# A change to a kernel

A Trainium2 kernel in raw Bass. Each change is traced through the code before it is run; then its result is given, and at the end why.

## The inputs

The reference program's inputs, by name, type and shape:

~~~text
x: float32 [3125, 256]
src: int32 [50000]
dst: int32 [50000]
edge_weight: float32 [50000]
L0_gnn_weight1: float32 [64, 256]
L0_gnn_weight2: float32 [64, 256]
L0_gnn_gamma: float32 [256]
L0_gnn_beta: float32 [256]
L0_ffn_W_gat: float32 [256, 16]
L0_ffn_att_src: float32 [4, 4]
L0_ffn_att_dst: float32 [4, 4]
L0_ffn_b_gat: float32 [16]
L0_ffn_ln_gamma: float32 [16]
L0_ffn_ln_beta: float32 [16]
L0_ffn_W1: float32 [4, 256, 512]
L0_ffn_b1: float32 [4, 512]
L0_ffn_W2: float32 [4, 512, 256]
L0_ffn_b2: float32 [4, 256]
L0_ffn_edge_index: int32 [2, 32768]
L1_gnn_W_qkv: float32 [256, 768]
L1_gnn_b_qkv: float32 [768]
L1_gnn_W_out: float32 [256, 256]
L1_gnn_b_out: float32 [256]
L1_ffn_gate_w: float32 [256, 16]
L1_ffn_gate_b: float32 [16]
L1_ffn_w1: float32 [16, 256, 512]
L1_ffn_b1: float32 [16, 512]
L1_ffn_w2: float32 [16, 512, 256]
L1_ffn_b2: float32 [16, 256]
L1_ffn_gamma: float32 [256]
L1_ffn_beta: float32 [256]
~~~

## The kernel

This version passes the check below. Parts that the changes do not touch are left out, as marked.

~~~python
from contextlib import ExitStack
import concourse.bass as bass
from concourse import mybir
F32 = mybir.dt.float32
BF16 = mybir.dt.bfloat16
I32 = mybir.dt.int32
F16 = mybir.dt.float16
ALU = mybir.AluOpType
ACT = mybir.ActivationFunctionType
AX = mybir.AxisListType.X
P = 128
N = 3125
# ... lines 13 to 32 left out
GI = 16
NGI = NI // GI
IU = 112
NU = 4 * IU
NGU = NU // GI
# ... lines 38 to 54 left out
class Count:
    def __init__(self, eng, sem):
        self.eng, self.sem, self.base, self.n, self.start = eng, sem, 0, 0, 0
# ... lines 58 to 60 left out
    def wait(self):
        if not (isinstance(self.base, int) and self.base + self.n == 0):
# ... lines 63 to 66 left out
    def at(self, i, per):
        if isinstance(i, int) and i == 0:
# ... lines 69 to 73 left out
def loop(eng, trips, body, first=0, aligned=False):
    body(first)
    if trips > first + 1:
        if aligned:
            eng.addr_align(FETCH, max_nops=0)
        with eng.Fori(first + 1, trips) as i:
            body(i)
def zero(i):
    return isinstance(i, int) and i == 0
def row(tile, t):
    return tile[:, bass.ds(t, 1), :].rearrange("p a d -> p (a d)")
def table_rows(tab):
    return tab.rearrange("(t p) f -> p t f", p=P)
def kernel_body(nc, x, src, dst, edge_weight, g0_w1, g0_w2, g0_gamma, g0_beta, f0_wgat,
# ... lines 88 to 108 left out
        def sem(name):
            own_sems.append(nc.alloc_semaphore(name=name + tag))
            return own_sems[-1]
# ... lines 112 to 115 left out
    def hold(eng, sem, value):
        if isinstance(value, int):
            eng.wait_ge(sem, value)
        else:
            name = str(eng.engine)
            if name not in ticks:
                ticks[name] = top.enter_context(nc.semaphore("tick_" + name.split(".")[-1]))
            eng.wait_ge(sem, value)
            eng.sem_inc(ticks[name], 1)
    with top:
# ... lines 126 to 138 left out
        pen_tab = dram("pen_tab", [NGU, P, PW])
        gate_tab = dram("gate_tab", [NGU, 2 * 8 * (GI + 1)])
# ... lines 141 to 174 left out
        def gnn0_phase(srcI, dlI, wI, tile_row, key_rows, nbrU, dlN, tile_u, goal_rows, zeros, XN, xn_table, edges, H, gam, bet,
                       keyC, lo, hi, carried, first, endrow, none_row, firstrow, pay_out, key_out, keep, pen, cont):
            ctx, sb, ps, sem = phase()
            with ctx:
# ... lines 179 to 207 left out
                squared = sem("squared")
# ... lines 209 to 268 left out
                ready, chain, built, ranked, weighed, b_done, b_out, expanded, rows_out, placed = (
                    sem(n) for n in ("ready", "chain", "built", "ranked", "weighed", "b_done", "b_out", "expanded", "rows_out", "placed"))
# ... lines 271 to 285 left out
                hots, gridded, totals, runs, stepped, shifted, lows, lows_turned, lows_made, lows_out = (
                    sem(n) for n in ("hots", "gridded", "totals", "runs", "stepped", "shifted", "lows", "lows_turned", "lows_made", "lows_out"))
                minus = {(1, 0), (2, 0), (3, 0), (2, 1), (3, 2), (1, 3)}
                TRIPS = NGI // 2
# ... lines 290 to 292 left out
                with nc.Block() as block:
                    @block.sync
                    def _(sp):
                        def keys(m, s, z):
                            at = bass.ds(m * GI + z * (GI // KZ), GI // KZ)
                            sp.dma_start(kb[:, s, z * (GI // KZ):(z + 1) * (GI // KZ), :].rearrange("p i e -> p (i e)"),
                                         key_rows[at, :].rearrange("i e -> (i e)").partition_broadcast(P)).then_inc(kb_in[s], 16)
                        def sort_keys(k, s):
                            sp.dma_start(keyB[:, s, :, :].rearrange("p j e -> p (j e)"),
                                         sort_tabs[0][bass.ds(k * JS * P, JS * P)].partition_broadcast(P)).then_inc(keyB_in[s], 16)
                        def sort_lows(k, s):
                            sp.dma_start(lowB[:, s, :, :].rearrange("p j e -> p (j e)"),
                                         sort_tabs[1][bass.ds(k * JS * P, JS * P)].partition_broadcast(P)).then_inc(lowB_in[s], 16)
                        def ahead(b):
                            for s in range(2):
# ... lines 308 to 312 left out
                                if not isinstance(b, int):
# ... lines 314 to 368 left out
                        with sp.Fori(CT + 1, TRIPS) as b:
# ... lines 370 to 375 left out
                    def _(dve):
# ... lines 377 to 486 left out
                        cu, c = Count(dve, unit_chain), Count(dve, chain)
# ... lines 488 to 505 left out
                        def unit_goals():
# ... lines 507 to 516 left out
                            cu.seq(v.tensor_copy(nbrU[:, :], psN[:, 0:NU]))
# ... lines 518 to 520 left out
                        def build(k, s, nth):
                            cols = bass.ds(k * JS, JS)
# ... lines 523 to 525 left out
                            for u in range(JS):
                                v.tensor_scalar(onelo[:, s, u, :], iota_h[:, 0:P], lo[:, bass.ds(k * JS + u, 1)], None, ALU.is_equal)
                            v.tensor_tensor(onehi[:, s, :, :], iota_free[:, 0:NH].unsqueeze(1).broadcast_to([P, JS, NH]),
                                            hi[:, cols].unsqueeze(2).broadcast_to([P, JS, NH]), ALU.is_equal).then_inc(onesies, 1)
                        def choose(k, s):
# ... lines 531 to 542 left out
                            if not isinstance(k, int) or k >= 2:
                                hold(dve, gathered, k - 1)
                            for u in range(JS):
                                v.tensor_scalar(hot_row[:, s, u, :], iota_h[:, 0:P], part[:, 0, u:u + 1], None, ALU.is_equal)
                                ins = v.tensor_scalar(hot_col[:, s, u, :], iota_h[:, :], part[:, 1, u:u + 1], carried[:, bass.ds(k * JS + u, 1)],
                                                      ALU.is_equal, ALU.mult)
                            ins.then_inc(spots, 1)
                        def count_on(i, s):
                            m = 2 * i + s
                            c.inc(v.tensor_copy(keyS[:, :], keyC[:, bass.ds(m * JS, JS)]))
# ... lines 553 to 565 left out
                        def pairs(b, s):
# ... lines 567 to 569 left out
                            cols = bass.ds(m * GI, GI)
                            for u in range(GI):
                                at = bass.ds(m * GI + u, 1)
# ... lines 573 to 584 left out
                        def tally(n, s):
                            cols = bass.ds(n * JS, JS)
                            if not isinstance(n, int) or n >= 2:
                                hold(dve, tallied, n - 1)
                            for u in range(JS):
                                v.tensor_scalar(onelo[:, s, u, :], iota_h[:, 0:P], lo[:, bass.ds(n * JS + u, 1)], None, ALU.is_equal)
# ... lines 591 to 623 left out
                        loop(dve, CT, counting)
# ... lines 625 to 628 left out
                        def placing(b):
# ... lines 630 to 638 left out
                            if c.n < PER:
                                dve.sem_inc(chain, PER - c.n)
                                c.n = PER
                        loop(dve, TRIPS, placing, CT, aligned=True)
                        c.end(TRIPS - CT)
# ... lines 644 to 650 left out
                        dve.wait_ge(expanded, 2 * QB * TRIPS)
# ... lines 652 to 662 left out
                        dve.sem_inc(hots, 1)
# ... lines 664 to 684 left out
                    def _(pe):
# ... lines 686 to 736 left out
                        def look_up(k, s):
                            hold(pe, splits, k + 1)
                            if not isinstance(k, int) or k >= 1:
# ... lines 740 to 749 left out
                        def pairs(b, head, between):
                            def expand(q):
                                hold(pe, b_out, QB * b + q + 1)
                                for h in range(2):
# ... lines 754 to 756 left out
                                    for x in range(2):
                                        u = 2 * r + x
                                        t = pe.value_load(tile_row[0:1, bass.ds(U * b + u, 1)], min_val=0, max_val=NT - 1)
                                        ins = nc.tensor.matmul(psV[:, r % 2, x, :], Bs[:, q % 2, 2 * h + x, :], XN[:, bass.ds(t, 1), :].rearrange("p a d -> p (a d)"),
                                                               start=True, stop=True)
                                    ins.then_inc(expanded, 1)
# ... lines 763 to 795 left out
                        loop(pe, CT, lambda b: pairs(b, lambda b, s: None, batches))
# ... lines 797 to 811 left out
                        loop(pe, TRIPS, lambda b: pairs(b, earlier_blocks, this_block), CT)
# ... lines 813 to 817 left out
                        pe.wait_ge(hots, 1)
# ... lines 819 to 830 left out
                    def _(act):
                        def equals_of(m, s, nth, z):
                            hold(act, kb_in[s], 16 * KZ * nth)
                            for u in range(QT * z, QT * (z + 1)):
                                a.activation(same[:, s, u, :], kb[:, s, u, :], ACT.Square, bias=srcI[:, bass.ds(m * GI + u, 1)]).then_inc(squared, 1)
                            part_ = same[:, s, QT * z:QT * (z + 1), :]
                            hold(act, squared, QT * (QG * m + z + 1))
                            a.activation(part_, part_, ACT.Relu, bias=ones[:, 0:1], scale=-1.0).then_inc(built, 1)
                        def body(b):
                            def rows(q):
                                for h in range(2):
                                    r = 2 * q + h
                                    hold(act, expanded, 2 * QB * b + r + 1)
                                    for x in range(2):
                                        u = 2 * r + x
                                        if not zero(b) or u >= VR:
                                            hold(act, added[u % NTAB], 16 * (b * (U // NTAB) + u // NTAB - VR // NTAB + 1))
                                    a.copy(Vs[:, 2 * r % VR:2 * r % VR + 2, :], psV[:, r % 2, :, :]).then_inc(rows_out, 1)
                            for q in range(QB):
                                hold(act, b_done, QB * b + q + 1)
                                if not zero(b) or q >= 2:
                                    hold(act, expanded, 2 * (QB * b + q - 1))
                                a.copy(Bs[:, q % 2, :, :], psB[:, q % 2, :, :]).then_inc(b_out, 1)
                                if q:
                                    rows(q - 1)
                                for z in ((0,), (1,), (2, 3), ())[q % QG]:
                                    if q < QG:
                                        equals_of(2 * b + 1, 1, b + 1, z)
                                    elif not isinstance(b, int) or b < TRIPS - 1:
                                        equals_of(2 * b + 2, 0, b + 2, z)
                            rows(QB - 1)
# ... lines 862 to 878 left out
                        loop(act, TRIPS - 1, body)
                        body(TRIPS - 1)
                    @block.gpsimd
                    def _(pool):
# ... lines 883 to 888 left out
                        def body(b):
                            for s in range(2):
                                hold(pool, placed, 2 * b + s + 1)
                                for u in range(GI):
                                    j = s * GI + u
                                    k = j % NTAB
                                    hold(pool, rows_out, U // 2 * b + j // 2 + 1)
                                    if not zero(b) or j >= NTAB:
                                        hold(pool, added[k], 16 * (b * (U // NTAB) + j // NTAB))
                                    pool.indirect_dma_start(out=sum_tabs[k], out_offset=bass.IndirectOffsetOnAxis(ap=spot[:, s, u:u + 1], axis=0),
                                                            in_=Vs[:, j % VR, :], in_offset=None, compute_op=ALU.add).then_inc(added[k], 16)
                        loop(pool, TRIPS, body)
                        for k in range(NTAB):
                            pool.wait_ge(added[k], 16 * (NI // NTAB))
        def gnn0_dense(H, gam, bet, XNT, w_dram, PN, sink):
            ctx, sb, ps, sem = phase()
            with ctx:
# ... lines 906 to 919 left out
                chain, added, turned, columns, mm1, ev1, counted = (sem(n) for n in ("chain", "added", "turned", "columns", "mm1", "ev1", "counted"))
# ... lines 921 to 925 left out
                with nc.Block() as block:
# ... lines 927 to 938 left out
                    def _(dve):
                        c = Count(dve, chain)
# ... lines 941 to 1114 left out
        def gat_phase(HG, XNT, b1T, cont, endrow, G, tile_u):
# ... lines 1116 to 1121 left out
            with ctx:
# ... lines 1123 to 1126 left out
                att_in, nulled, zeroed, scored, tabled, moved = (sem(n) for n in ("att_in", "nulled", "zeroed", "scored", "tabled", "moved"))
# ... lines 1128 to 1148 left out
                args, exps, states, stored, chain = (sem(n) for n in ("args", "exps", "states", "stored", "chain"))
# ... lines 1150 to 1160 left out
                goals = scans[:, 0:NGU * PW].rearrange("p (g w) -> p g w", w=PW)
                pens = ST[:, 0:NJ2 - 1, :].rearrange("p j w -> p (j w)")[:, 0:NGU * PW].rearrange("p (g w) -> p g w", w=PW)
                least, start, ways = sb("least", [P, NGU]), sb("start", [P, NGU]), sb("ways", [P, 2, NGU])
                gates = hotL[0:NGU, 0, :, :].rearrange("p b e -> p (b e)")[:, 0:2 * 8 * (GI + 1)].rearrange("p (n h i) -> p n h i", n=2, h=8)
# ... lines 1165 to 1169 left out
                with nc.Block() as block:
                    @block.gpsimd
                    def _(pool):
                        pool.wait_ge(scored, 1)
# ... lines 1174 to 1194 left out
                    def _(dve):
                        c = Count(dve, chain)
# ... lines 1197 to 1221 left out
                        dve.sem_inc(scored, 1)
# ... lines 1223 to 1358 left out
                        for n in range(2):
                            c.inc(v.tensor_copy(gates[:, n, :, 1 - n:1 - n + GI].rearrange("g h i -> g i h"),
                                                psL[0:NGU, 0, n * P:(n + 1) * P].rearrange("g (i h) -> g i h", h=8)))
# ... lines 1362 to 1390 left out
                    def _(pe):
# ... lines 1392 to 1441 left out
                        def turn_ways():
                            pe.wait_ge(ways_s, 1)
                            pe.wait_ge(warg, 1)
                            for n in range(2):
                                ins = nc.tensor.transpose(psL[0:NGU, 0, n * P:(n + 1) * P], ways[:, n, :], ident[:, :])
# ... lines 1447 to 1500 left out
                    def _(sp):
# ... lines 1502 to 1518 left out
                        sp.wait_ge(scored, 1)
# ... lines 1520 to 1525 left out
                        for n in range(STEPS):
# ... lines 1527 to 1531 left out
                            if n == SPREAD_AT:
                                sp.wait_ge(states, 1)
                                for i in range(GI):
                                    sp.dma_start(goals[8 * i:8 * i + 8, :, :],
                                                 bass.AP(goal_rows.tensor, i * P, ((0, 8), (GI * P, NGU), (1, P + 2)))).then_inc(goals_in, 16)
# ... lines 1537 to 1733 left out
        def gate_phase(SC, E, G, chosen=None, weight=None):
            ctx, sb, ps, sem = phase()
            with ctx:
# ... lines 1737 to 1739 left out
                arg, exped, chain = sem("arg"), sem("exped"), sem("chain")
                with nc.Block() as block:
                    @block.vector
                    def _(dve):
                        c = Count(dve, chain)
# ... lines 1745 to 1777 left out
        def dispatch_phase(chosen, token_of, place_of, block_expert, b1T, room, W2r):
# ... lines 1779 to 1781 left out
            with ctx:
# ... lines 1783 to 1798 left out
                chain, marked, summed, hots, joined = (sem(n) for n in ("chain", "marked", "summed", "hots", "joined"))
# ... lines 1800 to 1803 left out
                with nc.Block() as block:
# ... lines 1805 to 1814 left out
                    def _(pe):
# ... lines 1816 to 1820 left out
                        for g in range(NG):
                            pe.wait_ge(hots, g + 1)
# ... lines 1823 to 1827 left out
                    def _(dve):
                        c = Count(dve, chain)
# ... lines 1830 to 1865 left out
                        for g in range(NG):
# ... lines 1867 to 1873 left out
                            dve.sem_inc(hots, 1)
# ... lines 1875 to 1885 left out
        def sparse_experts_phase(block_expert, token_of, place_of, W1r, W2r, b1T, room):
# ... lines 1887 to 1889 left out
            with ctx:
# ... lines 1891 to 1903 left out
                def after(eng, sem_, value):
                    if not isinstance(value, int) or value > 0:
                        hold(eng, sem_, value)
                def there(k):
                    return not isinstance(k, int) or k < KB
                with nc.Block() as block:
# ... lines 1910 to 1930 left out
                    def _(pe):
# ... lines 1932 to 1945 left out
                        def down(k, s):
                            e = pe.value_load(block_expert[0:1, bass.ds(k, 1)], min_val=0, max_val=E3 - 1)
                            hold(pe, acted, k + 1)
                            after(pe, rows_read, k - 1)
                            for f in range(FC3):
                                ins = nc.tensor.matmul(psY[:, s % 2, 0:D], hT[:, s % 2, f, :], W2r[:, f, bass.ds(e, 1), :].rearrange("p a d -> p (a d)"),
# ... lines 1952 to 1957 left out
                        def body(i):
                            for s in range(S):
                                k = S * i + s
                                if there(k + 1):
                                    up(k + 1, (s + 1) % S)
                                if there(k + 2):
                                    turn(k + 2, (s + 2) % S, i if s + 2 < S else i + 1)
                                down(k, s)
                        loop(pe, PASSES - 1, body)
                        body(PASSES - 1)
                    @block.scalar
                    def _(act):
                        def relu(k, s):
                            e = act.value_load(block_expert[0:1, bass.ds(k, 1)], min_val=0, max_val=E3 - 1)
                            hold(act, hidden, k + 1)
                            after(act, rows_out, k - 1)
                            for f in range(FC3):
                                ins = a.activation(hT[:, s % 2, f, :], psH[:, s % 2, f * P:(f + 1) * P], ACT.Relu, bias=b1T[:, bass.ds(e * FC3 + f, 1)])
                            ins.then_inc(acted, 1)
                        relu(0, 0)
                        def body(i):
                            for s in range(S):
                                if there(S * i + s + 1):
                                    relu(S * i + s + 1, (s + 1) % S)
                        loop(act, PASSES - 1, body)
                        body(PASSES - 1)
                    @block.vector
                    def _(dve):
                        def first_weights(k, s):
                            e = dve.value_load(block_expert[0:1, bass.ds(k, 1)], min_val=0, max_val=E3 - 1)
                            after(dve, hidden, k - 1)
                            v.tensor_copy(w1c[:, s % 2, :, :], W1r[:, :, bass.ds(e, 1), :].rearrange("p c a f -> p c (a f)")).then_inc(w1_copied, 1)
# ... lines 1990 to 2003 left out
                        def body(i):
                            for s in range(S):
                                k = S * i + s
                                if there(k + 2):
                                    first_weights(k + 2, (s + 2) % S)
                                    spread(k + 2, (s + 2) % S)
                                e = dve.value_load(block_expert[0:1, bass.ds(k, 1)], min_val=0, max_val=E3 - 1)
                                hold(dve, rows_out, k + 1)
                                if not zero(i):
                                    hold(dve, y_out[s], 16 * i)
                                v.tensor_tensor(yb[:, s, :], psY[:, s % 2, 0:D], b2s[:, bass.ds(e, 1), :].rearrange("p a d -> p (a d)"), ALU.add).then_inc(rows_read, 1)
                        loop(dve, PASSES - 1, body)
                        body(PASSES - 1)
# ... lines 2017 to 2038 left out
                                sp.dma_start(gam[:, :], f1_gamma.partition_broadcast(P)).then_inc(p_in, 16)
                        sp.wait_ge(blanked, 3)
                        sp.dma_start(Y[0:TAIL_ROWS, END, :], xn_tab[END * P:N, :]).then_inc(rows_in[NG - 1], 16)
                        for n in range(2):
                            sp.dma_start(chosen_y[0:TAIL_ROWS, n, END, :], y_tab[n * NP + END * P:n * NP + N, :]).then_inc(rows_in[NG - 1], 16)
                        for g in range(NG):
                            sp.wait_ge(summed, g + 1)
                            t0, t1 = g * GT, min((g + 1) * GT, END)
                            sp.dma_start(table_rows(out[t0 * P:t1 * P, :]), X[:, t0:t1, :]).then_inc(out_stored, 16)
                        sp.dma_start(out[END * P:N, :], X[0:TAIL_ROWS, END, :]).then_inc(out_stored, 16)
                        sp.wait_ge(out_stored, 16 * (NG + 1))
                    @block.vector
                    def _(dve):
                        v.memset(Y[:, END, :], 0.0).then_inc(blanked, 1)
                        for n in range(2):
                            v.memset(chosen_y[:, n, END, :], 0.0).then_inc(blanked, 1)
                        def mix(g):
                            dve.wait_ge(rows_in[g], 16 * 3 * (1 + (g == NG - 1)))
                            for n in range(2):
                                for t in tiles(g):
                                    if n:
                                        dve.wait_ge(mixed, 2 * g * GT + t % GT + 1)
                                    v.scalar_tensor_tensor(Y[:, t, :], chosen_y[:, n, t, :], weight[:, n, t:t + 1], Y[:, t, :], ALU.mult, ALU.add).then_inc(mixed, 1)
                            for t in tiles(g):
                                dve.wait_ge(mixed, 2 * g * GT + GT + t % GT + 1)
                                v.bn_stats(st[:, t, :], Y[:, t, :]).then_inc(row_st, 1)
                            for t in tiles(g):
                                dve.wait_ge(row_st, t + 1)
                                v.bn_aggr(mv[:, t, :], st[:, t, :]).then_inc(stats, 1)
                        def scale(g):
                            dve.wait_ge(rooted, g + 1)
                            v.reciprocal(rs[:, group(g)], sd[:, group(g)]).then_inc(inverse, 1)
                            dve.wait_ge(inverse, g + 1)
                            v.scalar_tensor_tensor(back[:, group(g)], mv[:, group(g), 0], -1.0, rs[:, group(g)], ALU.mult, ALU.mult).then_inc(offset, 1)
                        def finish(g):
                            if g == 0:
                                dve.wait_ge(p_in, 16)
                            dve.wait_ge(normed, (g + 1) * GT)
                            v.tensor_tensor(Y[:, group(g), :], Y[:, group(g), :], gam[:, :].unsqueeze(1).broadcast_to([P, GT, D]), ALU.mult).then_inc(scaled, 1)
                            dve.wait_ge(scaled, g + 1)
                            v.tensor_tensor(X[:, group(g), :], X[:, group(g), :], Y[:, group(g), :], ALU.add).then_inc(summed, 1)
                        mix(0)
                        for g in range(NG):
                            if g + 1 < NG:
                                mix(g + 1)
                            scale(g)
                            if g:
                                finish(g - 1)
                        finish(NG - 1)
                    @block.scalar
                    def _(act):
                        for g in range(NG):
                            act.wait_ge(stats, (g + 1) * GT)
                            a.activation(sd[:, group(g)], mv[:, group(g), 1], ACT.Sqrt, bias=eps_col[:, :]).then_inc(rooted, 1)
                            act.wait_ge(offset, g + 1)
                            for t in tiles(g):
                                a.activation(Y[:, t, :], Y[:, t, :], ACT.Identity, bias=back[:, t:t + 1], scale=rs[:, t:t + 1]).then_inc(normed, 1)
        def attention_phase(nbrU, dlN, tile_u, Qs, acc):
            H, DH = 8, 32
            C1 = DH + 1
            SCALE = DH ** -0.5
            QU = 4
            HP, RING, LAG = GI // QU, 2 * GI // QU, 5
            SUM, MB = LAG + 2, 4
            TRIPS = NGU // 2
            AW = H * C1
            ctx, sb, ps, sem = phase()
            with ctx:
                KV = sb("KV", [P, 2, GI, 2 * D])
                hot, hotT = sb("hot", [P, RING * QU, P]), sb("hotT", [P, 2, QU * P])
                away, awayT, lowB = sb("away", [P, QU, P]), sb("awayT", [P, QU * P]), sb("lowB", [P, 2, HP, QU * P], F16)
                low_in = [sem("low_in0"), sem("low_in1")]
                S, ex = sb("S", [P, 2, GI, H]), sb("ex", [P, 2, GI, H])
                pen, gate = sb("pen", [P, 2, PW]), sb("gate", [1, 2, 2, H, GI + 1])
                F, R, E = (sb(n, [P, P]) for n in ("F", "R", "E"))
                M, A = R, F
                low, high = sb("low", [1, H, GI + 1]), sb("high", [1, H, GI + 1])
                Cf, Cb, turned, colS = sb("Cf", [1, H, GI + 1]), sb("Cb", [1, H, GI + 1]), sb("turned", [1, 2, GI, H]), sb("colS", [P, 2])
                fac, diag, star, facS = sb("fac", [H, 1]), sb("diag", [H, H]), sb("star", [H, 2, P]), sb("facS", [P, H])
                msg = sb("msg", [P, MB, QU, H, C1])
                iS = sb("iS", [P, 2, GI], I32)
                psQ, psO, psM = ps("psQ", [P, 2, QU * D]), ps("psO", [P, 2, 512]), ps("psM", [P, 512])
                kv_in, pen_in = [sem(f"kv_in{k}") for k in range(RING)], [sem(f"pen_in{k}") for k in range(2)]
                staged, chain, squared, hots, evac, expanded, q_read, scored = (
                    sem(n) for n in ("staged", "chain", "squared", "hots", "evac", "expanded", "q_read", "scored"))
                rows_s, ends, rowed, carried, cols_s, args, fac_out, exps, backs, exd = (
                    sem(n) for n in ("rows_s", "ends", "rowed", "carried", "cols_s", "args", "fac_out", "exps", "backs", "exd"))
                weighed, dens, outs, added, rescaled = (sem(n) for n in ("weighed", "dens", "outs", "added", "rescaled"))
                starred, laid, swept = sem("starred"), sem("laid"), sem("swept")
                def began(b, off):
                    return not isinstance(b, int) or RING * b + off >= 0
                def later(n, least):
                    return not isinstance(n, int) or n >= least
                with nc.Block() as block:
                    @block.gpsimd
                    def _(pool):
                        def body(b):
# ... lines 2136 to 2143 stand in the diff
                                        hold(pool, weighed, RING * (b - 1) + k + 1)
                                    q = RING * b + k
                                    if zero(b) and k >= 3:
                                        pool.wait_ge(q_read, k - 2)
                                    for u in range(QU * j, QU * j + QU):
                                        if not zero(b) and u % QU == 2:
                                            hold(pool, q_read, q - 1)
                                        pool.indirect_dma_start(out=KV[:, s, u, :], out_offset=None, in_=kv_tab,
                                                                in_offset=bass.IndirectOffsetOnAxis(ap=iS[:, s, u:u + 1], axis=0)).then_inc(kv_in[k], 16)
                        loop(pool, TRIPS, body)
                    @block.sync
# ... lines 2155 to 2165 stand in the diff
                                sp.dma_start(pen[:, s, :], pen_tab[bass.ds(g, 1), :, :].rearrange("a p w -> p (a w)")).then_inc(pen_in[s], 16)
# ... lines 2167 to 2173 stand in the diff
                    def _(dve):
                        c = Count(dve, chain)
                        flat = lambda t: t.rearrange("p h i -> p (h i)")
                        c.inc(v.memset(high[:, :, GI:GI + 1], -BIG))
                        c.inc(v.memset(Cf[:, :, :], -BIG))
                        c.inc(v.memset(acc[:, :, :], 0.0))
                        c.wait()
                        def products(b, k):
                            s, u, q = k // HP, k % HP * QU, RING * b + k
                            hold(dve, kv_in[k], 16 * QU * (b + 1))
                            hold(dve, expanded, q + 1)
                            v.tensor_tensor(KV[:, s, u:u + QU, 0:D], KV[:, s, u:u + QU, 0:D], psQ[:, k % 2, :].rearrange("p (x d) -> p x d", d=D),
                                            ALU.mult).then_inc(q_read, 1)
                        def scores(b, k):
                            s, u, q = k // HP, k % HP * QU, RING * b + k
                            hold(dve, q_read, q + 1)
                            v.tensor_reduce(S[:, s, u:u + QU, :], KV[:, s, u:u + QU, 0:D].rearrange("p x (h c) -> p x h c", c=DH), AX, ALU.add).then_inc(scored, 1)
                        def unit_ends(b, k):
                            g, o = 2 * b + k // HP, 1 - k // HP
                            hold(dve, pen_in[o], 32 * (b if o else b + 1))
                            hold(dve, rows_s, g)
                            v.tensor_tensor_scan(F[:, :], pen[:, o, 0:P], psM[:, 0:P], -BIG, ALU.add, ALU.max).then_inc(ends, 1)
                            v.tensor_tensor_scan(R[:, ::-1], pen[:, o, 1:P + 1][:, ::-1], psM[:, 0:P][:, ::-1], -BIG, ALU.add, ALU.max).then_inc(ends, 1)
                        def across(b, k, links):
                            g, o = 2 * b + k // HP, 1 - k // HP
                            if "rows" in links:
                                if later(g, 2):
                                    hold(dve, swept, 2 * (g - 1))
                                c.inc(v.tensor_copy(low[:, :, 0:1], Cf[:, :, GI:GI + 1]))
                            if "scans" in links:
                                hold(dve, laid, 2 * g)
                                hold(dve, chain, c.base + c.n)
                                if later(g, 2):
                                    hold(dve, carried, 2 * (g - 1))
                                v.tensor_tensor_scan(flat(Cf[:, :, :]), flat(gate[:, o, 0, :, :]), flat(low[:, :, :]), -BIG, ALU.add, ALU.max).then_inc(swept, 1)
                                v.tensor_tensor_scan(flat(Cb[:, :, :])[:, ::-1], flat(gate[:, o, 1, :, :])[:, ::-1], flat(high[:, :, :])[:, ::-1],
                                                     -BIG, ALU.add, ALU.max).then_inc(swept, 1)
                        def maxima(b, k):
                            g, o = 2 * b + k // HP, 1 - k // HP
                            hold(dve, cols_s, g)
                            c.inc(v.tensor_copy(colS[:, :], psM[:, 3 * P:3 * P + 2]))
                            hold(dve, chain, c.base + c.n)
                            c.inc(v.tensor_tensor_scan(F[:, :], pen[:, o, 0:P], psM[:, 0:P], colS[:, 0:1], ALU.add, ALU.max))
                            c.inc(v.tensor_tensor_scan(R[:, ::-1], pen[:, o, 1:P + 1][:, ::-1], psM[:, 0:P][:, ::-1], colS[:, 1:2], ALU.add, ALU.max))
                            hold(dve, chain, c.base + c.n)
                            c.inc(v.tensor_tensor(M[:, :], F[:, :], R[:, :], ALU.max))
                            hold(dve, chain, c.base + c.n)
                            v.tensor_scalar(fac[:, :], colS[0:H, 0:1], M[0:H, 0:1], 0.0, ALU.subtract, ALU.min).then_inc(args, 1)
                            v.tensor_tensor(A[:, :], psM[:, 0:P], M[:, :], ALU.subtract).then_inc(args, 1)
                        def tile_of(b, k, x):
                            q = RING * b + k - SUM
                            return dve.value_load(tile_u[0:1, bass.ds(QU * q + 2 * x, 1)], min_val=0, max_val=NT - 1)
                        def regroup(b, k, t):
                            g = 2 * b + (k - SUM) // HP
                            if not later(g, 1):
                                dve.sem_inc(rescaled, 1)
                            else:
                                hold(dve, exd, g + 1)
                                n = 2 * (RING * b + k - SUM)
                                if later(n, 1):
                                    hold(dve, added, n)
                                tile = acc[:, bass.ds(t, 1), :].rearrange("p a (h c) -> p (a h) c", h=H)
                                v.tensor_tensor(tile, tile, facS[:, :].unsqueeze(2).broadcast_to([P, H, C1]), ALU.mult).then_inc(rescaled, 1)
                        def add(b, k, x, t):
                            n = 2 * (RING * b + k - SUM) + x
                            hold(dve, outs, n + 1)
                            if later(n, 1):
                                hold(dve, added, n)
                            if x == 0 and (k - SUM) % HP == 0:
                                hold(dve, rescaled, 2 * b + (k - SUM) // HP + 1)
                            v.tensor_tensor(row(acc, t), row(acc, t), psO[:, x, 0:AW], ALU.add).then_inc(added, 1)
                        def weigh(b, k):
                            slot = (k - LAG) % RING
                            s, u = slot // HP, slot % HP * QU
                            hold(dve, exd, 2 * b + (k - LAG) // HP + 1)
                            v.tensor_tensor(msg[:, k % MB, :, :, 0:DH], KV[:, s, u:u + QU, D:2 * D].rearrange("p x (h c) -> p x h c", c=DH),
                                            ex[:, s, u:u + QU, :].unsqueeze(3).broadcast_to([P, QU, H, DH]), ALU.mult).then_inc(weighed, 1)
                        PER = 2 * (1 + 4)
                        def step(b, k, new=True):
                            j, past = k % HP, began(b, k - HP) and (new or k < HP)
# ... lines 2254 to 2263 left out
                            if summing and (k - SUM) % HP == 0:
# ... lines 2265 to 2281 left out
                        def body(b):
                            c.at(b, PER)
                            for k in range(RING):
                                step(b, k)
                            if c.n < PER:
                                dve.sem_inc(chain, PER - c.n)
                                c.n = PER
                        loop(dve, TRIPS, body, aligned=True)
                        c.end(TRIPS)
                        for k in range(SUM):
                            step(TRIPS, k, False)
                        dve.wait_ge(added, NU // 2)
                    @block.tensor
                    def _(pe):
                        def expand(b, k):
                            q = RING * b + k + 1
                            hold(pe, evac, q + 1)
                            if later(q, 2):
                                hold(pe, q_read, q - 1)
                            for x in range(QU):
                                if x % 2 == 0:
                                    t = pe.value_load(tile_u[0:1, bass.ds(QU * q + x, 1)], min_val=0, max_val=NT - 1)
                                ins = nc.tensor.matmul(psQ[:, (k + 1) % 2, x * D:(x + 1) * D], hotT[:, (k + 1) % 2, x * P:(x + 1) * P],
                                                       Qs[:, bass.ds(t, 1), :].rearrange("p a d -> p (a d)"), start=True, stop=True)
                            ins.then_inc(expanded, 1)
                        def out(b, k):
                            q, slot = RING * b + k - SUM, (k - SUM) % RING
                            hold(pe, hots, q + 1)
                            hold(pe, weighed, q + 1)
                            hold(pe, dens, q + 1)
                            for x in range(QU):
                                if x % 2 == 0 and later(q, 1):
# ... lines 2314 to 2318 left out
                        def step(b, k, new=True):
                            j, past = k % HP, began(b, k - HP) and (new or k < HP)
                            g, o = 2 * b + k // HP, 1 - k // HP
                            if past and j == 0:
                                hold(pe, scored, RING * b + k)
                                if later(g, 2):
# ... lines 2325 to 2346 left out
                        def body(b):
                            for k in range(RING):
                                step(b, k)
                        loop(pe, TRIPS, body)
                        for k in range(SUM):
                            step(TRIPS, k, False)
                    @block.scalar
                    def _(act):
                        def one_hots(b, k):
                            n, at = RING * b + k + 1, (k + 1) % RING * QU
                            slot, nth = (k + 1) // HP % 2, (n // RING if isinstance(n, int) else b + (k + 1) // RING) + 1
                            hold(act, low_in[slot], 16 * nth)
                            if later(n, 1):
                                hold(act, evac, n)
                            a.activation(awayT[:, :], lowB[:, slot, (k + 1) % HP, :], ACT.Square, bias=iota_part[:, 0:1]).then_inc(squared, 1)
                            if later(n, 1):
                                hold(act, hots, n)
                            for x in range(QU):
                                a.activation(away[:, x, :], iota_free[:, :], ACT.Square, bias=dlN[:, bass.ds(QU * n + x, 1)]).then_inc(squared, 1)
                            hold(act, squared, (QU + 1) * n + 1)
                            if later(n, 2):
                                hold(act, expanded, n - 1)
                            a.activation(hotT[:, (k + 1) % 2, :], awayT[:, :], ACT.Relu, bias=ones[:, 0:1], scale=-1.0).then_inc(evac, 1)
                            hold(act, squared, (QU + 1) * (n + 1))
                            if later(n, RING):
                                hold(act, outs, 2 * (n - RING) + 2)
                            a.activation(hot[:, at:at + QU, :], away[:, :, :], ACT.Relu, bias=ones[:, 0:1], scale=-1.0).then_inc(hots, 1)
                        def cut_node(b, k):
                            o = 1 - k // HP
                            hold(act, pen_in[o], 32 * (b if o else b + 1))
                            a.activation(star[:, 1, :], iota_free[0:H, :], ACT.Square, bias=pen[0:H, o, PW - 1:PW]).then_inc(starred, 1)
                            hold(act, starred, 2 * (2 * b + k // HP) - 1)
                            a.activation(star[:, 0, :], star[:, 1, :], ACT.Relu, bias=ones[0:H, 0:1], scale=-1.0).then_inc(starred, 1)
                            hold(act, starred, 2 * (2 * b + k // HP))
                            a.activation(star[:, 1, :], star[:, 0, :], ACT.Identity, bias=ones[0:H, 0:1], scale=-1.0)
                        def lay_ends(b, k):
                            g = 2 * b + k // HP
                            row_of = lambda j: psM[0:1, j * P:(j + 1) * P].rearrange("p (i h) -> p h i", h=H)
                            hold(act, rowed, g)
                            if later(g, 2):
# ... lines 2387 to 2389 left out
                        def turn_carries(b, k):
                            g = 2 * b + k // HP
                            if later(g, 2):
# ... lines 2393 to 2397 left out
                        def exponents(b, k):
                            g = 2 * b + k // HP
# ... lines 2400 to 2404 left out
                        def lay_exponents(b, k):
                            g, o = 2 * b + k // HP, 1 - k // HP
                            hold(act, backs, g)
                            if later(g, 2):
                                hold(act, rescaled, g - 1)
                            if later(g, 3):
                                hold(act, weighed, HP * (g - 2))
                            a.copy(facS[:, :], psM[:, 3 * P + 4:3 * P + 4 + H])
                            a.copy(ex[:, o, :, :].rearrange("p i h -> p (i h)"), psM[:, P:2 * P]).then_inc(exd, 1)
                        def sums(b, k):
                            q, slot = RING * b + k - LAG, (k - LAG) % RING
                            s, u = slot // HP, slot % HP * QU
                            hold(act, exd, 2 * b + (k - LAG) // HP + 1)
                            if later(q, MB):
                                hold(act, outs, 2 * (q - MB + 1))
                            a.copy(msg[:, k % MB, :, :, DH], ex[:, s, u:u + QU, :]).then_inc(dens, 1)
                        def step(b, k, new=True):
                            j, past = k % HP, began(b, k - HP) and (new or k < HP)
# ... lines 2423 to 2437 left out
                        def body(b):
                            for k in range(RING):
                                step(b, k)
                        loop(act, TRIPS, body, aligned=True)
                        for k in range(LAG):
                            step(TRIPS, k, False)
# ... lines 2444 to 2624 left out
        with i_ctx:
            nbrU = keep_sb(i_ctx, "nbrU", [P, NU], I32)
# ... lines 2627 to 2630 left out
            with f_ctx:
# ... lines 2632 to 2639 left out
                with h_ctx:
# ... lines 2641 to 2644 left out
                    with g_ctx:
# ... lines 2646 to 2650 left out
                        gnn0_phase(srcI, dlI, wI, tile_row, key_rows, nbrU, dlN, tile_u, goal_rows, zeros, XN, xn_tab, f0_edges, H0, gam0, bet0,
# ... lines 2652 to 2660 left out
            with q_ctx:
                Qs = keep_sb(q_ctx, "Qs", [P, NT, D])
                add_experts_phase(G0, xn_tab, g1_wqkv, g1_bqkv, kv_tab, Qs, dlN)
                attention_phase(nbrU, dlN, tile_u, Qs, agg1)
# ... lines 2665 to 2687 left out
def kernel(**inputs):
# ... lines 2689 to 2694 left out
    for name in _INS:
        arr = _np.ascontiguousarray(inputs[name])
        arrays[f"in_{name}_dram"] = arr
        args.append(nc.dram_tensor(f"in_{name}_dram", arr.shape, _mybir.dt.from_np(arr.dtype), kind="ExternalInput").ap())
# ... lines 2699 to 2702 left out
~~~

## The check

Each version is built for the chip and then run in the instruction-level simulator with its race detector on. The run must end, and the outputs must be finite and agree with the reference within bounds. A version can fail by a data race, a semaphore race, a deadlock, NaN or inf, wrong values, a read of memory that it has not written, or a refusal by the build. The simulator fills memory that was never written with NaN and refuses most reads of bytes that still belong to an earlier tile.

## Change 1, to the kernel above

~~~diff
--- before.py
+++ after.py
@@ -2136,8 +2136,7 @@
                             for s in range(2):
                                 if not zero(b):
                                     hold(pool, weighed, RING * (b - 1) + HP * s + 1)
-                                nc.gpsimd.tensor_copy(iS[:, s, :], nbrU[:, bass.ds((2 * b + s) * GI, GI)]).then_inc(staged, 1)
-                                hold(pool, staged, 2 * b + s + 1)
+                                hold(pool, staged, 16 * (2 * b + s + 1))
                                 for j in range(HP):
                                     k = HP * s + j
                                     if j and not zero(b):
@@ -2155,11 +2154,18 @@
                     def _(sp):
                         def lows(g, s):
                             sp.dma_start(lowB[:, s, :, :].rearrange("p j e -> p (j e)"), low_tab[bass.ds(g * GI * P, GI * P)].partition_broadcast(P)).then_inc(low_in[s], 16)
+                        def sources(g, s):
+                            sp.dma_start(iS[:, s, :], nbrU[:, bass.ds(g * GI, GI)]).then_inc(staged, 16)
+                        sources(0, 0)
                         for s in range(2):
                             lows(s, s)
                         def body(b):
                             for s in range(2):
                                 g = 2 * b + s
+                                if not isinstance(g, int) or g + 1 < NGU:
+                                    if later(g, 1):
+                                        hold(sp, q_read, HP * g)
+                                    sources(g + 1, 1 - s)
                                 if not zero(b):
                                     hold(sp, args, 2 * (g - 1))
                                     hold(sp, starred, 2 * (g - 2) + 1)
@@ -2167,7 +2173,8 @@
                                 sp.dma_start(gate[:, s, :, :, :].rearrange("p n h i -> p (n h i)"), gate_tab[bass.ds(g, 1), :]).then_inc(pen_in[s], 16)
                                 hold(sp, evac, HP * (g + 1))
                                 lows(g + 2, s)
-                        loop(sp, TRIPS, body)
+                        loop(sp, TRIPS - 1, body)
+                        body(TRIPS - 1)
                         for s in range(2):
                             sp.wait_ge(low_in[s], 16 * (TRIPS + 1))
                     @block.vector
~~~

### Trace

1. The diff, hunk by hunk.
- Hunk 1 (GpSimd, `attention_phase`): the `tensor_copy` into `iS[:, s, :]` and its `then_inc(staged, 1)` go; the wait becomes `hold(pool, staged, 16 * (2 * b + s + 1))`.
- Hunk 2 (SyncE): new `sources(g, s)`, a DMA from `nbrU[:, g*GI : (g+1)*GI]` to `iS[:, s, :]` that adds 16 to `staged`. `sources(0, 0)` stands before the loop; in the body `sources(g + 1, 1 - s)` follows `hold(sp, q_read, HP * g)` for g >= 1.
- Hunk 3 (SyncE): the loop runs `TRIPS - 1` trips and the last trip is peeled as `body(TRIPS - 1)`.

2. Constants. GI = 16, NU = 4 * 112 = 448, NGU = 28, TRIPS = 14, QU = 4, HP = 4, RING = 8. Groups g = 2b + s run from 0 to 27. `iS` is [128, 2, 16] I32 and `nbrU` is [128, 448] I32.

3. Operands and bounds. Both sides are I32 in SBUF, so no cast is asked of the SyncE queue. Each side is 128 partitions of one contiguous 64-byte run. The increment is 16, as a DMA needs. `nbrU` is written in `gnn0_phase` by `v.tensor_copy(nbrU[:, :], psN[:, 0:NU])`, an earlier phase; the phase boundary lines are left out. In the dynamic loop b runs 1 to 12, so g + 1 reaches 26, columns 416 to 431. In the peeled trip b = 13: g = 26 issues `sources(27, 1)`, columns 432 to 447; g = 27 fails `g + 1 < NGU` and issues nothing. No column passes 447.

4. Counts on `staged`. Loads for groups 0 to 27 give 28 * 16 = 448. The last GpSimd wait, b = 13, s = 1, is 16 * 28 = 448. The totals match. Slots: `sources(g + 1, 1 - s)` puts group 1 in slot 1, group 2 in slot 0; GpSimd reads group 2b + s from slot s, so the parity agrees. Peeling leaves the number of `lows` calls at 2 + 28, 15 per slot, and the final wait is 16 * 15 = 240.

5. Is a slot overwritten while gathers still read it? `sources(g + 1)` overwrites the slot of group g - 1, which the 16 gathers of that group read through `ap=iS[:, s, u:u + 1]`. The guard is `hold(sp, q_read, HP * g)`. `products` adds 1 to `q_read` per q, after `hold(dve, kv_in[k], 16 * QU * (b + 1))`. For g = 1: `q_read` >= 4 means products 0 to 3 finished, each after `kv_in[k]` reached 64, the full count of its four gathers. For g = 13: 52 covers q = 48 to 51, group 12. For g = 26: 104 covers group 25. The gathers of group g - 1 have completed before the overwrite; this closes.

6. Can the new wait form a cycle? `q_read` >= 4g needs products of group g - 1. They need gathers of group g - 1 (`staged` from a load issued earlier), and `expanded`, `evac` and `low_in` for that group, whose `lows(g - 1, ...)` was issued two groups before. VectorE steps of group g - 1 also wait on `pen_in` of group g - 2 (`unit_ends`, o = 1 - k // HP), issued by then. The `pen` load of group g is now delayed until products of group g - 1 end; it is first needed at the steps of group g + 1. Parts of the three `step` functions are left out. The printed waits show no cycle.

7. What did the removed lines guarantee? The copy ran on GpSimd itself, one at a time, and `hold(pool, staged, 2b + s + 1)` could be met by that copy alone. Now the increments come from DMAs on another queue. The question: can the value 16 * (g + 1) be met before load g has landed?

8. First trip on SyncE, in issue order: `sources(0, 0)`, `lows(0, 0)`, `lows(1, 1)`, then `body(0)`, s = 0, g = 0. The test `g + 1 < NGU` holds; `later(0, 1)` is false for the integer 0, so `hold(sp, q_read, ...)` is skipped, and `sources(1, 1)` is issued at once. No wait stands between `sources(0, 0)` and `sources(1, 1)`. Both add to the one semaphore `staged`, and both are in flight together.

9. First trip on GpSimd: `zero(b)` skips the `weighed` wait, then `pool.wait_ge(staged, 16)`. The Trainium skill, "DMA: Bandwidth & Descriptors", states that a DMA's 16 arrives as separate +1 writes from the SDMA engines, that completion is not first-in first-out per issuing engine, and that with two DMAs in flight on one semaphore the later one's early completions can fill the count of the earlier; it asks for one semaphore per in-flight slot. The same page says an engine's semaphore write lands after that engine's earlier writes. That orders each engine with itself only: engines 0 to 7 can post twice, once for each load, and bring `staged` to 16 while engines 8 to 15 have not written partitions 64 to 127 of `iS[:, 0, :]`. So the wait for 16 can be met by increments of either DMA. The gathers of group 0 then read `iS[:, 0, u:u + 1]` with no completion of load 0 behind them.

10. Later trips. Load 2 waits for `q_read` >= 4, which follows the gathers of group 0, which, of the waits on `staged`, follow only the wait for 16. GpSimd's wait for 32 comes after it issues the gathers of group 0. Nothing orders that wait before load 2 is issued except `q_read`: `q_read` >= 4 needs those gathers complete, not GpSimd past the wait for 32, and it does not need load 1 complete. So 32 could be filled by load 2 in place of part of load 1. In a middle trip, g = 13: load 14 waits on products of group 12, which do not depend on load 13, so the wait for 224 has the same ambiguity on a narrower schedule. The last wait, 448, is the full total and is unambiguous.

11. The neighbouring shared semaphores differ: `pen_in[s]` is waited at 32 per round, the full total of its two DMAs, and `low_in[s]` is per slot. Neither is altered.

12. Weighing. Operands, bounds, totals and the overwrite guard close (steps 3 to 5), and no cycle shows (step 6). The fault of steps 8 and 9 is structural: two unordered DMAs on `staged` and a wait for half their total, on every schedule, at GpSimd's first printed wait in the phase. The unordered read of `iS[:, 0, :]` is a consequence and comes after that wait, so a data-race report ranks second. The ambiguity of step 10 comes later. The forecast is a semaphore race at `hold(pool, staged, 16)`.

Verdict before the run: it fails with a semaphore race (chance of passing: 7 in 100).

### Result

The version failed with a semaphore race.

~~~text
SemaphoreRace: Pool (I-12206) waits for semaphore $114 staged_6 >= 16, which can be met by SP (I-12494) (incremented it to 16) and also by SP (I-12497) (incremented it to 32): on hardware the wait may pass after either.
~~~

## Trying a fix

Steps 8 and 9 found it: I-12206 is Pool's wait on `staged_6` for 16; the SP increments to 16 and 32, I-12494 and I-12497, are `sources(0, 0)` and `sources(1, 1)`. A repair needs one semaphore per slot, which also cures step 10; a SyncE wait between loads would serialize them.

~~~diff
--- before.py
+++ after.py
@@ -2120,6 +2120,7 @@
                 psQ, psO, psM = ps("psQ", [P, 2, QU * D]), ps("psO", [P, 2, 512]), ps("psM", [P, 512])
                 kv_in, pen_in = [sem(f"kv_in{k}") for k in range(RING)], [sem(f"pen_in{k}") for k in range(2)]
-                staged, chain, squared, hots, evac, expanded, q_read, scored = (
-                    sem(n) for n in ("staged", "chain", "squared", "hots", "evac", "expanded", "q_read", "scored"))
+                staged = [sem(f"staged{k}") for k in range(2)]
+                chain, squared, hots, evac, expanded, q_read, scored = (
+                    sem(n) for n in ("chain", "squared", "hots", "evac", "expanded", "q_read", "scored"))
                 rows_s, ends, rowed, carried, cols_s, args, fac_out, exps, backs, exd = (
                     sem(n) for n in ("rows_s", "ends", "rowed", "carried", "cols_s", "args", "fac_out", "exps", "backs", "exd"))
@@ -2137,5 +2138,5 @@
                                 if not zero(b):
                                     hold(pool, weighed, RING * (b - 1) + HP * s + 1)
-                                hold(pool, staged, 16 * (2 * b + s + 1))
+                                hold(pool, staged[s], 16 * (b + 1))
                                 for j in range(HP):
                                     k = HP * s + j
@@ -2156,5 +2157,5 @@
                             sp.dma_start(lowB[:, s, :, :].rearrange("p j e -> p (j e)"), low_tab[bass.ds(g * GI * P, GI * P)].partition_broadcast(P)).then_inc(low_in[s], 16)
                         def sources(g, s):
-                            sp.dma_start(iS[:, s, :], nbrU[:, bass.ds(g * GI, GI)]).then_inc(staged, 16)
+                            sp.dma_start(iS[:, s, :], nbrU[:, bass.ds(g * GI, GI)]).then_inc(staged[s], 16)
                         sources(0, 0)
                         for s in range(2):
~~~

Each slot gets 14 loads, so its last wait, 16 * 14 = 224, equals its total. Load g + 2 follows `q_read` >= HP * (g + 1), hence the gathers of group g and the Pool wait before them; no later increment can fill that wait. The phase holds one more semaphore, and no wait is added. The remaining risk is a cycle through the `q_read` wait on SyncE and left-out `step` lines, or a limit on semaphores; both seem small. Chance of passing: 88 in 100.

The patched version passed the check.

The run confirms that the race on `staged` is gone and that no deadlock or second fault appears in the simulator; the patched version was not run on a chip. The patch cures the fault. Two loads may still be in flight, each with its own count, so no overlap and no part of the change is given up; the cost is one more semaphore. The printed lines show no other place to mend. One semaphore per slot is not the only sound repair: with one shared semaphore, each load could be issued after the full count of the load before it, which would give up the overlap of the two loads.

## Why change 1 failed

The rule that decides is in the Trainium skill, "DMA: Bandwidth & Descriptors": a DMA's 16 arrives as separate engine increments, so a later DMA in flight can fill an earlier one's count. Before the change `staged` counted GpSimd's own `tensor_copy`, each waited for before the next.

A chip would be exposed too (not run): the page reports stale partitions on trn2 from this pattern, and here the gathers could take offsets from `iS` before they land.

The trace in hindsight. Steps 8 and 9 decided it, and they hold. Step 3 left the phase boundary behind `nbrU` open, and step 6 rested on `step` functions that are partly left out; step 10's claim that products do not need the next load likely holds but rests on the same lines. The patched version keeps `hold(sp, q_read, HP * g)`, the peeled trip and the read of `nbrU`, so in the simulator the cycle, overwrite and bounds doubts close. The later ambiguity of step 10 was not shown by a run: the check stopped at the first wait, and the patched version lacks it.

To carry over. When a compute copy into a double buffer is replaced by a DMA issued ahead, check whether two such DMAs can be in flight on one semaphore while a wait asks for less than their total, starting with the first trip, where guards are skipped. Where that is so, give each in-flight slot its own semaphore, or wait for the full total, or order the later DMA after the wait or after the full count of the earlier DMA.
